# A change to a kernel

A Trainium2 kernel in raw Bass. Each change is traced through the code before it is run; then its result is given, and at the end why.

## The inputs

From the reference program:

~~~python
kernel_name = 'mk_perceiver_d1_seqx_r2_258c3a'
~~~

The reference program's inputs, by name, type and shape:

~~~text
x: float32 [16, 64, 512]
ctx_1024: float32 [16, 1601, 512]
mask_BxSxS2_ik1: int32 [16, 64, 1601]
L0_xattn_gamma: float32 [512]
L0_xattn_beta: float32 [512]
L0_attn_W_qkv: float32 [1536, 512]
L0_attn_W_out: float32 [512, 512]
L0_ffn_router_w: float32 [8, 512]
L0_ffn_expert_w1: float32 [8, 2048, 512]
L0_ffn_expert_w2: float32 [8, 512, 2048]
~~~

## The kernel

This version passes the check below. Parts that the changes do not touch are left out, as marked.

~~~python
from contextlib import ExitStack
import concourse.bass as bass
from concourse import mybir
ALU = mybir.AluOpType
ACT = mybir.ActivationFunctionType
AX = mybir.AxisListType
F32 = mybir.dt.float32
F32R = mybir.dt.float32r
I32 = mybir.dt.int32
P = 128
BATCH, SEQ, D = 16, 64, 512
T = 1601
TILES = BATCH * SEQ // P
KC = D // P
BLK = 512
CHUNKS = -(-T // P)
T_REST = T - (CHUNKS - 1) * P
NBLK = -(-T // BLK)
# ... lines 19 to 21 left out
WB, WBLK = 2 * FB, KC * BLK
# ... lines 23 to 28 left out
WIDTHS = (288, 320, 288, 272, 256, 248, 240, 240)
# ... lines 30 to 36 left out
TURN = 7
SCALE = float(D) ** -0.5
EPS = 1e-5
MASKED = -9000000000000000.0
LIMIT = 2.0 ** 53
# ... lines 42 to 51 left out
RESTS = 2
LAST = TILES - 1
def fill_order():
    for which in ("wq", "wk", "m"):
        for n in range(KC):
            yield which, 0, n
    for kind in ("xq", "rest0", "rest1"):
# ... lines 59 to 62 left out
    for kind in ("xq", "rest0", "rest1"):
# ... lines 64 to 69 left out
        for kind, t in (("logit", r - 3), ("xn", r - 2), ("qr", r), ("rank", r - 3), ("g", r - 2), ("s", r - 2),
                        ("u", r - 2), ("pt", r - 2), ("out", r - 2), ("xq", r + 1), ("rest0", r + 1),
                        ("rest1", r + 1), ("xr", r - 2)):
# ... lines 73 to 76 left out
    for kind, t in (("logit", LAST - 2), ("xn", LAST - 1), ("rank", LAST - 2), ("g", LAST - 1), ("s", LAST - 1),
                    ("u", LAST - 1), ("pt", LAST - 1), ("xn", LAST), ("out", LAST - 1), ("g", LAST),
                    ("s", LAST), ("pt", LAST), ("u", LAST), ("xr", LAST - 1), ("out", LAST),
                    ("logit", LAST - 1), ("xr", LAST), ("logit", LAST), ("rank", LAST - 1), ("rank", LAST)):
        yield kind, t, 0
FILLS = list(fill_order())
FILL = {key: i for i, key in enumerate(FILLS)}
# ... lines 84 to 90 stand in the diff
def copied_at(kind, t, n=0):
    i = FILL[kind, t, n]
    return ACTS[i], ACTS[:i + 1].count(ACTS[i])
def bank_at(kind, t, n=0):
    if kind == "wk":
        return n
    return NBLK + FILL[kind, t, n] % BANKS
def bank_before(kind, t, n=0):
# ... lines 99 to 106 left out
        self.engine, self.semaphore, self.before, self.n = engine, semaphore, 0, 0
    def then_next(self, instruction):
        instruction.then_inc(self.semaphore, 1)
        self.n += 1
        self.engine.wait_ge(self.semaphore, self.before + self.n)
    def enter(self, turn, per_turn):
        self.start = self.before + self.n
        self.before, self.n, self.per_turn = turn * per_turn + self.start, 0, per_turn
    def leave(self, turns):
        assert self.n == self.per_turn, self.n
        self.before, self.n = self.start + turns * self.per_turn, 0
# ... lines 118 to 128 left out
    def __init__(self, kind, turn=None):
        self.kind, self.turn, self.width = kind, turn, KINDS[kind]
# ... lines 131 to 136 left out
STATIC = [Window(kind) for kind in range(EXPERTS)]
# ... lines 138 to 155 left out
def build(nc, x, ctx_in, ctx_turned, mask, gamma, beta, w_qkv, w_out, w_router, w1, w2, consts, acc):
    tokens_x = nc.dram_tensor("tokens_x", (TOKENS + P, D), F32, kind="Internal").ap()
    slots_m = nc.dram_tensor("slots_m", (PLACES * P, ROW), F32, kind="Internal").ap()
    with ExitStack() as stack:
        def sb(name, shape, dt=F32):
            return stack.enter_context(nc.sbuf_tensor(name, shape, dt))
        def sem(name):
            return stack.enter_context(nc.semaphore(name))
# ... lines 164 to 167 left out
        xn_parts = sb("xn_parts", [P, 2, KC, P], F32R)
        own_space = sb("own_space", [P, 2 * P + KC * EXPERTS])
        row_no = sb("row_no", [P, PLACES], I32)[:]
        with nc.sbuf_tensor("arena", [P, 45704], F32) as arena:
            pass
        with (nc.sbuf_tensor("before_raw", [P, 13312], F32), nc.sbuf_tensor("w_raw_a", [P, 6, WBLK], F32) as w_raw_a,
              nc.sbuf_tensor("w_raw_b", [P, 2, WBLK], F32) as w_raw_b):
            pass
        with (nc.sbuf_tensor("before_values", [P, 2048], F32), nc.sbuf_tensor("values_high", [P, KC, D], F32R) as values_high):
# ... lines 177 to 183 stand in the diff
        high_c = sb("high_c", [P, 2, WBLK], F32R)
        h_ring = sb("h_ring", [P, RING, 2, WIDEST], F32R)
        yT = sb("yT", [P, KC, WIDEST])
        sb("gap", [P, 256])
        high_a = sb("high_a", [P, 2, WBLK], F32R)
        yb_space = sb("yb_space", [P, 2 * D])
        low_a = sb("low_a", [P, 6, WBLK], F32R)
        low_b = sb("low_b", [P, 2, WBLK], F32R)
        high_b = sb("high_b", [P, 4, WBLK], F32R)
# ... lines 193 to 197 left out
        def view(at, *dims):
            n = 1
            for d in dims:
                n *= d
            a = arena[:, at:at + n]
            if len(dims) == 2:
                a = a.rearrange("p (a b) -> p a b", a=dims[0])
            if len(dims) == 3:
                a = a.rearrange("p (a b c) -> p a b c", a=dims[0], b=dims[1])
            return a
# ... lines 208 to 210 left out
        me = cst[:, C_ME:C_ME + 1]
        spare = cst[:, C_SPARE:C_SPARE + 1]
# ... lines 213 to 233 stand in the diff
        raw_q, raw_k = [view(17408 + i * WBLK, KC, D) for i in range(2)]
        turned_q, turned_k = [view(21504 + i * WBLK, KC, D) for i in range(2)]
        turned_v = turned_q
        probT = view(37888, CHUNKS, P)
        nobody = view(37888, PLACES, ROW)
        xqT = view(39552, KC, P)
        xq = arena[:, 40064:40064 + D]
# ... lines 241 to 244 left out
        rest = [view(42632 + i * 2 * D, 2, D) for i in range(RESTS)]
        hot = [arena[:, 42632 + i * WIDTHS[0]:42632 + (i + 1) * WIDTHS[0]] for i in range(2)]
        zeros = arena[:, 43400:43400 + D]
        place_no = arena[:, 43912:43912 + WIDTHS[0]]
        place_no_i = arena[:, 43912 + WIDTHS[0]:43912 + 2 * WIDTHS[0]].bitcast(I32)
        yb = [yb_space[:, i * D:(i + 1) * D] for i in range(2)]
        xg = [rows_space[:, t, :] for t in range(3)]
# ... lines 252 to 258 stand in the diff
        top, negtop = small[:, 10:11], small[:, 12:14]
        rowsum, inv = small[:, 14:16], small[:, 16:17]
# ... lines 261 to 268 left out
        logit, logit2, tmp, rank = rt(EXPERTS), rt(EXPERTS), rt(EXPERTS), rt(EXPERTS)
# ... lines 270 to 272 left out
        both = [rt(EXPERTS) for _ in range(2)]
# ... lines 274 to 289 left out
        used = rt(1).bitcast(I32)
        hot_place = [rt(1) for _ in range(2)]
        more_e, more_at = rt(MORE).bitcast(I32), rt(MORE).bitcast(I32)
        assert at[0] <= 1120
        ps = stack.enter_context(nc.psum_tensor("ps", [P, 8 * BLK], F32))
        def bank(i, n=1):
            return ps[:, i * BLK:(i + n) * BLK]
# ... lines 297 to 302 stand in the diff
        ctx_last_here = [sem(f"ctx_last_here{b}") for b in range(NBLK - 1)]
        ctxT_here = [sem(f"ctxT_here{b}") for b in range(NBLK - 1)]
        rest_here = [sem(f"rest_here{i}") for i in range(RESTS)]
        mask_in = sem("mask_in")
        v_own, p_own = sem("v_own"), sem("p_own")
        xq_ready = sem("xq_ready")
        filled = sem("filled")
        copied = {True: sem("copied_by_act"), False: sem("copied_by_dve")}
        scored = sem("scored")
        bound_ready = sem("bound_ready")
# ... lines 313 to 358 left out
        def runs(j):
            return 0 <= j < TILES
        def carry_waits(dve):
            dve.memset(small[:, 20:21], 0.0)
        def carry_pool_waits(pool, own, column=22):
# ... lines 364 to 368 left out
        def wait_copied(eng, kind, t, n=0):
            act, count = copied_at(kind, t, n)
            eng.wait_ge(copied[act], count)
        @block.sync
        def _(sp):
# ... lines 374 to 382 left out
            def load_rest(p):
                for b in range(2):
                    sp.dma_start(rest[p % RESTS][0:T_REST, b, :], ctx_in[2 * p + b, (CHUNKS - 1) * P:T, :]
                                 ).then_inc(rest_here[p % RESTS], 16)
            def load_turned(p, blk):
                if p >= 1:
                    sp.wait_ge(scored, scored_at(p - 1, blk))
                for b in range(2):
# ... lines 391 to 399 stand in the diff
                sp.dma_start(acc[t * P:(t + 1) * P, :], tile_of(t)).then_inc(acc_set, 16)
            def store_token(t):
                sp.wait_ge(xn2_ready, t + 1)
                sp.dma_start(tokens_x[t * P:(t + 1) * P, :], xr[t % 2]).then_inc(x_out[t % 2], 16)
            for raw, first, here in ((raw_q, 0, wq_in), (raw_k, KC, wk_in)):
                for k in range(KC):
                    sp.dma_start(raw[:, k, :], w_qkv[:, (first + k) * D:(first + k + 1) * D]).then_inc(here[k], 16)
            sp.dma_start(res[:, 0:D], x[0:P, :]).then_inc(x_in, 16)
# ... lines 408 to 416 left out
            load_mask(1)
            for blk in range(NBLK - 1):
# ... lines 419 to 430 stand in the diff
                    sp.dma_start(res[:, 3 * D:].rearrange("p (t d) -> p t d", d=D),
# ... lines 432 to 439 stand in the diff
                        load_block(sp, 0, 2 * blk)
                        load_block(sp, 0, 2 * blk + 1)
                if runs(r - 2):
# ... lines 443 to 478 left out
                            load_block(sp, e, j)
        @block.gpsimd
        def _(pool):
# ... lines 482 to 491 stand in the diff
                pool.tensor_tensor(tile_of(j), tile_of(j), bet, ALU.add).then_inc(biased, 1)
            def places_kept(t):
# ... lines 494 to 497 left out
            def send(t):
                par = t % 2
                if 1 <= t < LAST:
                    places_kept(t)
                pool.wait_ge(gates_ready, t + 1)
                pool.wait_ge(pos_ready, t + 1)
                carry_pool_waits(pool, own)
                for n in range(TOP_K):
                    where = bass.IndirectOffsetOnAxis(ap=pos[par][:, n:n + 1], axis=0)
                    pool.indirect_dma_start(out=slots_m, out_offset=where, in_=meta[par][:, n, :], in_offset=None
                                            ).then_inc(sent, 16)
# ... lines 509 to 513 left out
            pool.wait_ge(gb_in, 32)
            add_bias(0)
            bounds(1)
# ... lines 517 to 526 stand in the diff
                pool.dma_start(ahead[ring][:, 0:n, :], slots_m[bass.ds(row, n * P), :].rearrange("(t p) d -> p t d", p=P)
                               ).then_inc(here, 16)
            def gather(w, ring):
                for t, (a, m) in enumerate(w.tiles):
                    carry_pool_waits(pool, rows, 27)
# ... lines 532 to 546 left out
            pool.wait_ge(pv_block, NBLK * TILES)
# ... lines 548 to 593 left out
        def _(pe):
            att_ps = bank(NBLK - 1)
            def open_fill(kind, t, n=0):
                if (prev := bank_before(kind, t, n)) is not None:
                    act, count = prev
                    pe.wait_ge(copied[act], count)
                return bank(bank_at(kind, t, n))
            def turn_pieces(kind, raw, here):
                for k in range(KC):
                    pe.wait_ge(here[k], 16)
                    for hc in range(KC):
                        mm = pe.transpose(bank(bank_at(kind, 0, hc))[:, k * P:(k + 1) * P], raw[:, k, hc * P:(hc + 1) * P],
                                          ident)
                        if k == KC - 1:
                            mm.then_inc(filled, 1)
            def turn_weights(kind, raw, hc):
                o = open_fill(kind, 0, hc)
                for k in range(KC):
                    mm = pe.transpose(o[:, k * P:(k + 1) * P], raw[:, k, hc * P:(hc + 1) * P], ident)
                mm.then_inc(filled, 1)
            def fold(kind, left, right):
                for m in range(KC):
                    o = open_fill(kind, 0, m)
                    for hc in range(KC):
                        if kind == "m" and m == 0:
                            wait_copied(pe, "wk", 0, hc)
                        mm = pe.matmul(o, left[:, hc, m * P:(m + 1) * P], right[:, hc, :],
                                       start=(hc == 0), stop=(hc == KC - 1))
                    mm.then_inc(filled, 1)
            def turn_rows(kind, t, rows):
                o = open_fill(kind, t)
                for k in range(KC):
                    mm = pe.transpose(o[:, k * P:(k + 1) * P], rows[:, k * P:(k + 1) * P], ident)
                mm.then_inc(filled, 1)
# ... lines 628 to 630 left out
            def turn_rest(p):
                pe.wait_ge(rest_here[p % RESTS], p // RESTS * 32 + 32)
                for b in range(2):
                    o = open_fill(f"rest{b}", p)
                    for k in range(KC):
                        mm = pe.transpose(o[:, k * P:k * P + T_REST], rest[p % RESTS][0:T_REST, b, k * P:(k + 1) * P],
                                          ident[0:T_REST, 0:T_REST])
                    mm.then_inc(filled, 1)
            def scores(p, blk):
# ... lines 640 to 644 left out
                for k in range(KC):
                    for b in range(2):
                        mm = pe.matmul(bank(blk)[64 * b:64 * b + 64, :], xqT[:, k, 64 * b:64 * b + 64],
                                       ctxT[blk][:, b, k, :], start=(k == 0), stop=(k == KC - 1))
                mm.then_inc(scored, 1)
            def rest_scores(p):
                wait_copied(pe, "rest1", p)
                o = open_fill("qr", p)
                for k in range(KC):
                    for b in range(2):
                        mm = pe.matmul(o[64 * b:64 * b + 64, 0:T_REST], xqT[:, k, 64 * b:64 * b + 64],
                                       ctxT_rest[:, b, k, :], start=(k == 0), stop=(k == KC - 1))
                mm.then_inc(filled, 1)
            def turn_prob(j):
                pe.wait_ge(exp_done, j + 1)
                for n, blk in enumerate(PV_ORDER):
# ... lines 661 to 667 stand in the diff
                n = PV_ORDER.index(blk)
                if n == 0 and j >= 1:
                    pe.wait_ge(att_read, j)
                wait_copied(pe, "p", j, n)
                if blk < NBLK - 1 and j == LAST:
                    pe.wait_ge(ctx_last_here[blk], 32)
                elif blk < NBLK - 1:
# ... lines 675 to 678 left out
                for c in chunks:
                    m = P if c < CHUNKS - 1 else T_REST
                    for b in range(2):
                        here = ctxb_last if j == LAST else ctxb
                        rows = here[blk][:, b, c % 4, :] if blk < NBLK - 1 else rest[j % RESTS][0:T_REST, b, :]
                        mm = pe.matmul(att_ps[64 * b:64 * b + 64, :], probT[0:m, c, 64 * b:64 * b + 64], rows,
                                       start=(n == 0 and c == chunks[0]),
                                       stop=(n == NBLK - 1 and c == chunks[-1]))
                mm.then_inc(pv_block, 1)
            def turn_first(t):
# ... lines 689 to 702 stand in the diff
                    for b in range(2):
                        q = slice(64 * b, 64 * b + 64)
# ... lines 705 to 711 stand in the diff
                    pe.matmul(o, high, values_high[:, k, :], start=(k == 0), stop=False)
                    pe.matmul(o, high, values_low[k], start=False, stop=False)
                    mm = pe.matmul(o, low, values_high[:, k, :], start=False, stop=(k == KC - 1))
                    if k == KC - 1:
                        mm.then_inc(filled, 1)
            def turn_own_probs(t):
                wait_copied(pe, "s", t)
                o = open_fill("pt", t)
                pe.transpose(o[:, 0:P], pr, ident).then_inc(filled, 1)
            def weigh(t):
# ... lines 722 to 724 left out
                pe.matmul(o, prT, uu, start=True, stop=True).then_inc(filled, 1)
# ... lines 726 to 728 left out
            def router(t):
# ... lines 730 to 733 left out
                for k in range(KC):
                    mm = pe.matmul(o[:, 0:EXPERTS], xrT[:, k, :], rw_sb[:, k, :], start=(k == 0), stop=(k == KC - 1))
                mm.then_inc(filled, 1)
            def ranks(t):
# ... lines 738 to 741 left out
                pe.matmul(o, before_me, both[par], start=False, stop=True).then_inc(filled, 1)
# ... lines 743 to 751 left out
            def hot_rows(t):
                pe.wait_ge(hot_ready, t - LAST + 2)
                for k in range(KC):
                    mm = pe.matmul(bank(k)[:, 0:WIDTHS[0]], xr[t % 2][:, k * P:(k + 1) * P], hot[t % 2],
                                   start=False, stop=(t == LAST))
                    if t == LAST:
                        mm.then_inc(x_turned, 1)
# ... lines 759 to 781 left out
            for r in range(1, TILES):
# ... lines 783 to 793 left out
                if r == 2:
                    for n in range(KC - 2, KC):
                        wait_copied(pe, "m", 0, n)
                    wait_copied(pe, "vo", 0, KC - 1)
# ... lines 798 to 850 left out
            def turn_x(w, t):
# ... lines 852 to 855 left out
                for k in range(KC):
                    mm = pe.transpose(o[:, k * P:k * P + m], xg[t][0:m, k * P:(k + 1) * P], ident[0:m, 0:m])
                mm.then_inc(x_turned, 1)
            def turn_y(w, t):
# ... lines 860 to 865 left out
                for d in range(KC):
                    mm = pe.transpose(bank(TURN)[0:m, d * P:(d + 1) * P], yT[:, d, a:a + m], ident)
                mm.then_inc(y_turned, 1)
            def up(w, c):
# ... lines 870 to 880 left out
                for k in range(KC):
                    cols = slice(k * BLK + q * P, k * BLK + (q + 1) * P)
                    pe.matmul(o, w_high[2 * f][:, cols], high[:, k, 0:w.width], start=(k == 0), stop=False)
                    pe.matmul(o, w_high[2 * f][:, cols], low[:, k, 0:w.width], start=False, stop=False)
                    mm = pe.matmul(o, w_low[2 * f][:, cols], high[:, k, 0:w.width], start=False, stop=(k == KC - 1))
                mm.then_inc(up_done, 1)
            def down(w, c, only=None):
# ... lines 888 to 898 left out
                if w.turned:
                    for d in range(KC):
                        o = bank(UP_BANKS + d)[:, 0:w.width]
                        cols = slice(q * BLK + d * P, q * BLK + (d + 1) * P)
                        pe.matmul(o, high[:, cols], h_high[:, 0:w.width], start=first, stop=False)
                        pe.matmul(o, high[:, cols], h_low[:, 0:w.width], start=False, stop=False)
                        mm = pe.matmul(o, low[:, cols], h_high[:, 0:w.width], start=False, stop=final)
                else:
                    cols = slice(q * BLK, (q + 1) * BLK)
                    for t, (a, m) in enumerate(w.tiles):
# ... lines 909 to 913 left out
                        mm = pe.matmul(o, h_low[:, a:a + m], high[:, cols], start=False, stop=final)
                        if final and w.kind == EXPERTS - 1 and t == 0:
                            mm.then_inc(first_tile_done, 1)
                if only != 0:
                    mm.then_inc(down_done, 1)
# ... lines 919 to 952 left out
        def _(act):
            def copy_fill(kind, t, dst, n=0, shown=None):
                act.wait_ge(filled, filled_at(kind, t, n))
                o = bank(bank_at(kind, t, n))
                act.copy(dst, shown(o) if shown else o).then_inc(copied[True], 1)
            def by_chunk(o):
                return o.rearrange("p (k t) -> p k t", k=KC)
            def copy_query(p):
                act.wait_ge(filled, filled_at("xq", p))
                act.mul(xqT, by_chunk(bank(bank_at("xq", p))), SCALE).then_inc(copied[True], 1)
# ... lines 963 to 965 left out
            def copy_probs(j):
                for n, blk in enumerate(PV_ORDER):
                    if blk < NBLK - 1:
                        copy_fill("p", j, probT[:, 4 * blk:4 * blk + 4, :], n, lambda o: o.rearrange("p (c q) -> p c q", c=4))
                    else:
                        copy_fill("p", j, probT[0:T_REST, CHUNKS - 1, :], n, lambda o: o[0:T_REST, 0:P])
            def load_rest(p):
                act.wait_ge(pv_block, summed_at(p - RESTS, NBLK - 1))
                for b in range(2):
                    act.dma_start(rest[p % RESTS][0:T_REST, b, :], ctx_in[2 * p + b, (CHUNKS - 1) * P:T, :]
# ... lines 976 to 982 stand in the diff
                if t == 0:
                    act.wait_ge(pr_clear, 1)
                else:
                    act.wait_ge(filled, filled_at("pt", t - 1))
                o = bank(bank_at("s", t))
                for b in range(2):
                    q = slice(64 * b, 64 * b + 64)
                    e = nc.scalar.activation(pr[q, 64 * b:64 * b + 64], o[q, 64 * b:64 * b + 64], ACT.Exp,
# ... lines 991 to 1000 stand in the diff
            def split_high(w, j):
                act.wait_ge(raw_here[j], w.at([1] * len(KINDS), 1) * 16)
                act.copy(w_high[j], w_raw[j]).then_inc(w_high_ready, 1)
            act.dma_start(ident, consts[:, C_ID:C_ID + P]).then_inc(id_in, 16)
            act.wait_ge(id_in, 16)
            act.copy(small[:, 26:27], ident[:, 0:1])
            for kind, dst in (("wq", turned_q), ("wk", turned_k)):
                for n in range(0, KC, 2):
                    copy_fill(kind, 0, dst[:, n, :], n)
            act.dma_start(cst[:, C_TRI:], consts[:, C_TRI:]).then_inc(cst_in, 16)
            act.dma_start(res[:, D:2 * D], x[P:2 * P, :]).then_inc(x1_in, 16)
# ... lines 1012 to 1019 stand in the diff
                copy_fill("wv", 0, turned_v[:, n, :], n)
            copy_query(1)
            copy_rest(1)
            exps(0)
            for n in range(KC):
                act.wait_ge(filled, filled_at("vo", 0, n))
                act.copy(values_high[:, n, :], bank(bank_at("vo", 0, n))).then_inc(vo_high, 1)
            act.wait_ge(zero_out, 16)
# ... lines 1028 to 1035 stand in the diff
                if runs(r - 2):
                    copy_fill("g", r - 2, gT, shown=by_chunk)
                if runs(r + 1):
                    load_rest(r + 1)
                if runs(r - 2):
                    own_exps(r - 2)
                    copy_fill("u", r - 2, uu)
                if runs(r + 1):
                    copy_query(r + 1)
                    copy_rest(r + 1)
                if runs(r - 2):
# ... lines 1047 to 1069 stand in the diff
            gate_exp(LAST)
            def gelu(w, c):
                act.wait_ge(up_done, w.at(PER_CHUNK, c + 1))
                wait_past(act, h_ready, w.at(PER_CHUNK, c - 1))
                nc.scalar.activation(hid[:, c % 2, 0:w.width], bank(c % UP_BANKS)[:, 0:w.width], ACT.Gelu).then_inc(gelu_done, 1)
            def high_h(w, c):
                act.wait_ge(gelu_done, w.at(PER_CHUNK, c + 1))
                wait_past(act, down_done, w.at(PER_CHUNK, c - RING + 1))
                act.copy(h_ring[:, c % RING, 0, 0:w.width], hid[:, c % 2, 0:w.width]).then_inc(h_high_ready, 1)
# ... lines 1079 to 1083 left out
            def keep_y(w):
                act.wait_ge(down_done, w.at(PER_CHUNK, FC))
                wait_past(act, y_turned, w.at(PER_TURNED_TILE))
                for d in range(2):
                    act.copy(yT[:, d, 0:w.width], bank(UP_BANKS + d)[:, 0:w.width]).then_inc(yT_by_act, 1)
            nc.scalar.activation(small[:, 26:27], half, ACT.Gelu)
            for k in range(KC):
                act.wait_ge(x_turned, k + 1)
                act.copy(xT_parts[0][0][:, k, 0:WIDTHS[0]], bank(k)[:, 0:WIDTHS[0]]).then_inc(x_high_ready, 1)
# ... lines 1093 to 1121 left out
        def _(dve):
# ... lines 1123 to 1145 left out
            def copy_fill(kind, n, dst):
                dve.wait_ge(filled, filled_at(kind, 0, n))
                dve.tensor_copy(dst, bank(bank_at(kind, 0, n))).then_inc(copied[False], 1)
            def queries(p):
                dve.wait_ge((x_in, x1_in, x2_in, x_rest_in)[min(p, 3)], 16)
                if p >= 1:
                    dve.wait_ge(filled, filled_at("xq", p - 1))
# ... lines 1153 to 1171 stand in the diff
                own.then_next(dve.reciprocal(inv, rowsum[:, j % 2:j % 2 + 1]))
                dve.wait_ge(pv_block, j * NBLK + NBLK)
                moments(bank(NBLK - 1))
                own.then_next(dve.tensor_scalar(var, mv[:, 1:2], inv, inv, ALU.mult, ALU.mult))
                rsqrt(var)
                own.then_next(dve.tensor_tensor(rstd, rstd, inv, ALU.mult))
                if j == 0:
                    dve.wait_ge(filled, filled_at("vo", 0, KC - 1))
                else:
                    dve.wait_ge(filled, filled_at("xn", j - 1))
                dve.scalar_tensor_tensor(out=att, in0=bank(NBLK - 1), scalar=mv[:, 0:1], in1=gam,
                                         op0=ALU.subtract, op1=ALU.mult).then_inc(att_read, 1)
                dve.wait_ge(att_read, j + 1)
                dve.wait_ge(biased, j + 1)
                dve.scalar_tensor_tensor(out=tile_of(j), in0=att, scalar=rstd, in1=tile_of(j),
                                         op0=ALU.mult, op1=ALU.add).then_inc(res1, 1)
            def first_norm(t):
                dve.wait_ge(res1, t + 1)
                if t == 0:
                    dve.wait_ge(filled, filled_at("vo", 0, KC - 1))
                if t >= 1:
                    dve.wait_ge(filled, filled_at("xn", t - 1))
                normalize(xn, tile_of(t)).then_inc(xn_ready, 1)
            def tops(t):
                dve.wait_ge(filled, filled_at("s", t))
# ... lines 1197 to 1200 left out
                dve.tensor_scalar(own_negtop, own_top, -SCALE, None, ALU.mult).then_inc(top_ready, 1)
# ... lines 1202 to 1204 left out
            def copy_pt(t):
                own_sums(t)
                dve.wait_ge(filled, filled_at("pt", t))
# ... lines 1208 to 1213 stand in the diff
                dve.wait_ge(filled, filled_at("out", t))
                dve.scalar_tensor_tensor(out=tile_of(t), in0=bank(bank_at("out", t)), scalar=own_inv,
                                         in1=tile_of(t), op0=ALU.mult, op1=ALU.add).then_inc(copied[False], 1)
                wait_copied(dve, "out", t)
                if t >= 2:
                    dve.wait_ge(filled, filled_at("xr", t - 2))
                    dve.wait_ge(x_out[t % 2], t // 2 * 16)
                normalize(xr[t % 2], tile_of(t)).then_inc(xn2_ready, 1)
            def route_first(t):
                par = t % 2
                dve.wait_ge(filled, filled_at("logit", t))
                dve.tensor_copy(logit, bank(bank_at("logit", t))[:, 0:EXPERTS]).then_inc(copied[False], 1)
                wait_copied(dve, "logit", t)
                src = logit
                for n in range(TOP_K):
                    own.then_next(dve.tensor_reduce(best[:, n:n + 1], src, AX.X, ALU.max))
                    if n == 1:
                        dve.tensor_tensor(ratio[par], best[:, 1:2], best[:, 0:1], ALU.subtract).then_inc(ratio_set, 1)
# ... lines 1232 to 1240 left out
                dve.tensor_tensor(cum[t + 1], cum[t], both[par], ALU.add).then_inc(picked, 1)
            def gates(t):
# ... lines 1243 to 1249 left out
                dve.tensor_tensor(meta[par][:, 1, 0:1], ratio[par], meta[par][:, 0, 0:1], ALU.mult).then_inc(gates_ready, 1)
            def route_second(t):
                par = t % 2
                dve.wait_ge(filled, filled_at("rank", t))
                dve.tensor_tensor(rank, bank(bank_at("rank", t))[:, 0:EXPERTS], room_row, ALU.add).then_inc(copied[False], 1)
                wait_copied(dve, "rank", t)
# ... lines 1256 to 1259 left out
            def hot_places(t):
                par = t % 2
                dve.wait_ge(filled, filled_at("rank", t))
                own.then_next(dve.scalar_tensor_tensor(out=hot_place[par], in0=bank(bank_at("rank", t))[:, 0:1], scalar=1.0,
                                                       in1=both[par][:, 0:1], op0=ALU.add, op1=ALU.mult))
                dve.tensor_scalar(hot[par], place_no, hot_place[par], None, ALU.is_equal).then_inc(hot_ready, 1)
            def split_low(w, j):
                dve.wait_ge(w_high_ready, w.at(PER_BLOCK, j + 1))
                dve.tensor_tensor(w_low[j], w_raw[j], w_high[j].bitcast(F32), ALU.subtract).then_inc(w_ready, 1)
# ... lines 1269 to 1273 left out
            dve.tensor_scalar(nobody[:, :, 1].bitcast(I32), row_no, float(TOKENS), None, ALU.add
                              ).then_inc(table_set, 1)
            dve.memset(pr, 0.0).then_inc(pr_clear, 1)
            own.then_next(dve.memset(cum[0], 0.0))
            for kind, dst in (("wq", turned_q), ("wk", turned_k)):
# ... lines 1279 to 1286 stand in the diff
            for p in range(EXPERTS):
                own.then_next(dve.memset(capacity[:, p:p + 1], float(WIDTHS[p])))
            queries(1)
            softmax(0)
            for n in range(KC):
                dve.wait_ge(vo_high, n + 1)
                dve.tensor_tensor(values_low[n], bank(bank_at("vo", 0, n)), values_high[:, n, :].bitcast(F32), ALU.subtract
                                  ).then_inc(copied[False], 1)
            for r in range(1, TILES):
# ... lines 1296 to 1303 stand in the diff
                if runs(r + 1):
                    queries(r + 1)
                if runs(r - 2):
# ... lines 1307 to 1334 left out
            for k in range(KC):
                dve.wait_ge(x_high_ready, k + 1)
                dve.tensor_tensor(xT_parts[0][1][:, k, 0:WIDTHS[0]], bank(k)[:, 0:WIDTHS[0]],
                                  xT_parts[0][0][:, k, 0:WIDTHS[0]].bitcast(F32), ALU.subtract).then_inc(x_ready, 1)
# ... lines 1339 to 1343 left out
            def count_order():
# ... lines 1345 to 1356 left out
                dve.tensor_scalar(row_i, order_f, float(ROOM * P), None, ALU.mult).then_inc(order_ready, 1)
# ... lines 1358 to 1389 left out
            def low_h(w, c):
                dve.wait_ge(h_high_ready, w.at(PER_CHUNK, c + 1))
                dve.tensor_tensor(h_ring[:, c % RING, 1, 0:w.width], hid[:, c % 2, 0:w.width],
                                  h_ring[:, c % RING, 0, 0:w.width].bitcast(F32), ALU.subtract).then_inc(h_ready, 1)
# ... lines 1394 to 1498 left out
~~~

## The check

Each version is built for the chip and then run in the instruction-level simulator with its race detector on. The run must end, and the outputs must be finite and agree with the reference within bounds. A version can fail by a data race, a semaphore race, a deadlock, NaN or inf, wrong values, a read of memory that it has not written, or a refusal by the build. The simulator fills memory that was never written with NaN and refuses most reads of bytes that still belong to an earlier tile.

## Change 1, to the kernel above

~~~diff
--- before.py
+++ after.py
@@ -84,7 +84,7 @@
 def by_act(kind, t, n):
     if kind == "pt":
         return t == LAST - 1
-    return n % 2 == 0 if kind in ("wq", "wk", "m") else kind not in ("vo", "out", "qr", "logit", "rank")
+    return n % 2 == 0 if kind in ("wq", "wk") else kind not in ("m", "vo", "out", "qr", "logit", "rank")
 ACTS = [by_act(kind, t, n) for kind, t, n in FILLS]
 def filled_at(kind, t, n=0):
     return FILL[kind, t, n] + 1
@@ -177,7 +177,13 @@
             pass
         with (nc.sbuf_tensor("before_low0", [P, 7680], F32), nc.sbuf_tensor("values_low0", [P, D], F32R) as values_low0):
             pass
-        with (nc.sbuf_tensor("before_low1", [P, 40576], F32), nc.sbuf_tensor("values_low1", [P, D], F32R) as values_low1):
+        with nc.sbuf_tensor("scores_high", [P, KC, D], F32R) as scores_high:
+            pass
+        with (nc.sbuf_tensor("before_scores", [P, 11394], F32), nc.sbuf_tensor("scores_low0", [P, 3, D], F32R) as scores_low0):
+            pass
+        with (nc.sbuf_tensor("before_scores3", [P, 40576], F32), nc.sbuf_tensor("scores_low3", [P, D], F32R) as scores_low3):
+            pass
+        with (nc.sbuf_tensor("before_low1", [P, 5632], F32), nc.sbuf_tensor("values_low1", [P, D], F32R) as values_low1):
             pass
         with (nc.sbuf_tensor("before_low2", [P, 44680], F32), nc.sbuf_tensor("values_low2", [P, 2, D], F32R) as values_low2):
             pass
@@ -213,21 +219,19 @@
         expert_key = cst[:, C_EXP:C_EXP + EXPERTS]
         room_at = cst[:, C_ROOM:C_ROOM + EXPERTS]
         slot_no = cst[:, C_SLOT:C_END].rearrange("p (s e) -> p s e", e=EXPERTS)
-        scores_w = view(0, KC, D)
+        scores_low = [scores_low0[:, 0, :], scores_low0[:, 1, :], scores_low0[:, 2, :], scores_low3[:]]
         values_low = [values_low1[:], values_low2[:, 0, :], values_low2[:, 1, :], values_low0[:]]
         xn = arena[:, 4096:4608]
         xnT = view(4608, KC, P)
         gT = view(5120, KC, P)
-        uu = arena[:, 5632:6144]
+        uu = arena[:, 5120:5632]
         xr = [arena[:, 6144 + i * D:6144 + (i + 1) * D] for i in range(2)]
         xrT = view(7168, KC, P)
         raw_v, raw_out = [view(4096 + i * WBLK, KC, D) for i in range(2)]
         pr, prT = own_space[:, 0:P], own_space[:, P:2 * P]
         rw_sb = own_space[:, 2 * P:].rearrange("p (k e) -> p k e", k=KC)
-        mask_sb = arena[:, 8192:8192 + T].bitcast(I32)
-        bound = arena[:, 9793:9793 + T]
-        prob = arena[:, 11394:11394 + T]
-        prob_by_row = prob[:, 0:T - T_REST].rearrange("q (b p c) -> q b c p", p=P, c=BLK // P)
+        prob = [arena[:, 8192 + i * T:8192 + (i + 1) * T] for i in range(2)]
+        prob_by_row = [both[:, 0:T - T_REST].rearrange("q (b p c) -> q b c p", p=P, c=BLK // P) for both in prob]
         ctxb = [view(13312 + i * 4096, 2, 4, D) for i in range(NBLK - 1)]
         ctxT = [view(25600 + i * 4096, 2, KC, BLK) for i in range(NBLK - 1)]
         ctxb_last = [view(25600 + i * 4096, 2, 4, D) for i in range(NBLK - 1)]
@@ -252,7 +256,7 @@
         xT_parts = [[xT[:, par, part, :].rearrange("p (k t) -> p k t", k=KC) for part in range(2)] for par in range(2)]
         w_raw = [w_raw_a[:, j, :] for j in range(6)] + [w_raw_b[:, j, :] for j in range(2)]
         w_low = [low_a[:, j, :] for j in range(6)] + [low_b[:, j, :] for j in range(2)]
-        w_high = ([high_a[:, j, :] for j in range(2)] + [high_b[:, j, :] for j in range(4)]
+        w_high = ([high_a[:, 0, :], high_b[:, 0, :], high_a[:, 1, :]] + [high_b[:, j, :] for j in range(1, 4)]
                   + [high_c[:, j, :] for j in range(2)])
         stats, mv, rstd = small[:, 0:6], small[:, 6:8], small[:, 8:9]
         var, half = small[:, 9:10], small[:, 18:19]
@@ -297,6 +301,7 @@
         x_in, x1_in, x2_in, x_rest_in = sem("x_in"), sem("x1_in"), sem("x2_in"), sem("x_rest_in")
         id_in, cst_in, gb_in = sem("id_in"), sem("cst_in"), sem("gb_in")
         wq_in, wk_in = [[sem(f"{name}_in{k}") for k in range(KC)] for name in ("wq", "wk")]
+        m_high = sem("m_high")
         vo_high, xn_high, xn_split = sem("vo_high"), sem("xn_high"), sem("xn_split")
         wv_in, wo_in, rw_in = sem("wv_in"), sem("wo_in"), sem("rw_in")
         ctx_here = [sem(f"ctx_here{b}") for b in range(NBLK - 1)]
@@ -391,9 +396,9 @@
                     sp.dma_start(ctxT[blk][:, b, :, :], ctx_turned[2 * p + b, :, LOADED_TURNED - 1 - blk, :, :]
                                  ).then_inc(ctxT_here[blk], 16)
             def load_mask(p):
-                if p >= 1:
-                    sp.wait_ge(bound_ready, p)
-                sp.dma_start(mask_sb, mask[p * P:(p + 1) * P, :]).then_inc(mask_in, 16)
+                if p >= 2:
+                    sp.wait_ge(filled, filled_at("p", p - 2, NBLK - 1))
+                sp.dma_start(prob[p % 2].bitcast(I32), mask[p * P:(p + 1) * P, :]).then_inc(mask_in, 16)
             def store_sum(t):
                 act, count = copied_at("out", t)
                 sp.wait_ge(copied[act], count)
@@ -419,12 +424,12 @@
                 load_turned(1, blk)
             load_ctx(0, 0)
             sp.dma_start(res[:, 2 * D:3 * D], x[2 * P:3 * P, :]).then_inc(x2_in, 16)
-            load_mask(2)
             sp.wait_ge(filled, filled_at("vo", 0, KC - 1))
             load_ctx(0, 1)
             load_ctx(0, 2)
             for r in range(1, TILES):
                 if runs(r + 1):
+                    load_mask(r + 1)
                     for blk in range(NBLK - 1):
                         load_turned(r + 1, blk)
                 if r == 1:
@@ -432,8 +437,6 @@
                                  x[3 * P:, :].rearrange("(t p) d -> p t d", p=P)).then_inc(x_rest_in, 16)
                 for blk in range(NBLK - 1):
                     load_ctx(r, blk)
-                    if blk == 0 and runs(r + 2):
-                        load_mask(r + 2)
                 if r == LAST:
                     for blk in range(NBLK - 1):
                         sp.wait_ge(pv_block, summed_at(LAST - 1, blk))
@@ -482,10 +485,9 @@
             own = Steps(pool, p_own)
             def bounds(p):
                 pool.wait_ge(mask_in, p * 16 + 16)
-                if p >= 1:
-                    wait_copied(pool, "qr", p - 1)
                 carry_pool_waits(pool, own)
-                pool.tensor_scalar(bound, mask_sb, 0, MASKED - LIMIT, ALU.is_equal, ALU.mult).then_inc(bound_ready, 1)
+                pool.tensor_scalar(prob[p % 2], prob[p % 2].bitcast(I32), 0, MASKED - LIMIT, ALU.is_equal, ALU.mult
+                                   ).then_inc(bound_ready, 1)
             def add_bias(j):
                 pool.wait_ge(xq_ready, j + 1)
                 carry_pool_waits(pool, own)
@@ -517,10 +519,10 @@
             pool.wait_ge(zero_out, 16)
             for r in range(1, TILES):
                 add_bias(r)
+                if runs(r - 3):
+                    send(r - 3)
                 if runs(r + 1):
                     bounds(r + 1)
-                if runs(r - 3):
-                    send(r - 3)
             rows = Steps(pool, row_steps)
             def table(w, row, ring, here):
                 n = len(w.tiles)
@@ -661,7 +663,7 @@
                     o = open_fill("p", j, n)
                     for c in range(4 * blk, min(4 * blk + 4, CHUNKS)):
                         m = P if c < CHUNKS - 1 else T_REST
-                        rows = prob_by_row[:, blk, c % 4, :] if blk < NBLK - 1 else prob[:, c * P:T]
+                        rows = prob_by_row[j % 2][:, blk, c % 4, :] if blk < NBLK - 1 else prob[j % 2][:, c * P:T]
                         mm = pe.transpose(o[0:m, (c % 4) * P:(c % 4 + 1) * P], rows, ident)
                     mm.then_inc(filled, 1)
             def sums(j, blk):
@@ -689,14 +691,22 @@
                 pe.wait_ge(xn_ready, t + 1)
                 turn_rows("xn", t, xn)
             def keys(t):
-                wait_copied(pe, "xn", t)
+                pe.wait_ge(xn_high, t + 1)
                 o = open_fill("g", t)
                 for hc in range(KC):
+                    cols = slice(hc * P, (hc + 1) * P)
                     for k in range(KC):
-                        mm = pe.matmul(o[:, hc * P:(hc + 1) * P], scores_w[:, k, hc * P:(hc + 1) * P], xnT[:, k, :],
-                                       start=(k == 0), stop=(k == KC - 1))
+                        pe.matmul(o[:, cols], scores_high[:, k, cols], xn_parts[:, 0, k, :], start=(k == 0), stop=False)
+                        pe.matmul(o[:, cols], scores_low[k][:, cols], xn_parts[:, 0, k, :], start=False, stop=False)
+                pe.wait_ge(xn_split, t + 1)
+                for hc in range(KC):
+                    cols = slice(hc * P, (hc + 1) * P)
+                    for k in range(KC):
+                        mm = pe.matmul(o[:, cols], scores_high[:, k, cols], xn_parts[:, 1, k, :],
+                                       start=False, stop=(k == KC - 1))
                 mm.then_inc(filled, 1)
             def own_scores(t):
+                wait_copied(pe, "xn", t)
                 wait_copied(pe, "g", t)
                 o = open_fill("s", t)
                 for k in range(KC):
@@ -705,7 +715,6 @@
                         mm = pe.matmul(o[q, q], gT[:, k, q], xnT[:, k, q], start=(k == 0), stop=(k == KC - 1))
                 mm.then_inc(filled, 1)
             def values(t, rows=range(KC)):
-                pe.wait_ge(xn_split, t + 1)
                 o = open_fill("u", t)
                 for k in rows:
                     high, low = xn_parts[:, 0, k, :], xn_parts[:, 1, k, :]
@@ -976,7 +985,7 @@
                                   ).then_inc(rest_here[p % RESTS], 16)
             def exps(j):
                 act.wait_ge(negtop_ready, j + 1)
-                nc.scalar.activation(prob, prob, ACT.Exp, bias=negtop[:, j % 2:j % 2 + 1], scale=1.0,
+                nc.scalar.activation(prob[j % 2], prob[j % 2], ACT.Exp, bias=negtop[:, j % 2:j % 2 + 1], scale=1.0,
                                      accum_out=rowsum[:, j % 2:j % 2 + 1]).then_inc(exp_done, 1)
             def own_exps(t):
                 act.wait_ge(top_ready, t + 1)
@@ -991,10 +1000,10 @@
                                              bias=own_negtop[q, :], scale=SCALE, accum_out=own_sum[q, :])
                 e.then_inc(copied[True], 1)
             def high_xn(t):
-                wait_copied(act, "xn", t)
+                act.wait_ge(filled, filled_at("xn", t))
                 if t >= 1:
                     act.wait_ge(filled, filled_at("u", t - 1))
-                act.copy(xn_parts[:, 0, :, :], xnT).then_inc(xn_high, 1)
+                act.copy(xn_parts[:, 0, :, :], by_chunk(bank(bank_at("xn", t)))).then_inc(xn_high, 1)
             def gate_exp(t):
                 act.wait_ge(ratio_set, t + 1)
                 nc.scalar.activation(ratio[t % 2], ratio[t % 2], ACT.Exp).then_inc(ratio_ready, 1)
@@ -1012,8 +1021,9 @@
             act.dma_start(gam, gamma.partition_broadcast(P)).then_inc(gb_in, 16)
             act.dma_start(bet, beta.partition_broadcast(P)).then_inc(gb_in, 16)
             act.dma_start(rw_sb, w_router.rearrange("p (k e) -> p k e", k=KC)).then_inc(rw_in, 16)
-            for n in range(0, KC, 2):
-                copy_fill("m", 0, scores_w[:, n, :], n)
+            for n in range(KC):
+                act.wait_ge(filled, filled_at("m", 0, n))
+                act.copy(scores_high[:, n, :], bank(bank_at("m", 0, n))).then_inc(m_high, 1)
             copy_query(0)
             copy_rest(0)
             for n in range(KC):
@@ -1028,8 +1038,8 @@
             for r in range(1, TILES):
                 copy_probs(r - 1)
                 if runs(r - 2):
+                    high_xn(r - 2)
                     copy_fill("xn", r - 2, xnT, shown=by_chunk)
-                    high_xn(r - 2)
                 if runs(r - 3):
                     gate_exp(r - 3)
                 exps(r)
@@ -1047,23 +1057,23 @@
                     copy_fill("xr", r - 2, xrT, shown=by_chunk)
             copy_probs(LAST)
             gate_exp(LAST - 2)
-            for j in range(2):
-                split_high(STATIC[0], j)
+            split_high(STATIC[0], 0)
+            high_xn(LAST - 1)
             copy_fill("xn", LAST - 1, xnT, shown=by_chunk)
-            high_xn(LAST - 1)
             copy_fill("g", LAST - 1, gT, shown=by_chunk)
             own_exps(LAST - 1)
             copy_fill("u", LAST - 1, uu)
             copy_fill("pt", LAST - 1, prT, shown=lambda o: o[:, 0:P])
             act.wait_ge(pv_block, NBLK * TILES)
+            high_xn(LAST)
             copy_fill("xn", LAST, xnT, shown=by_chunk)
-            high_xn(LAST)
-            split_high(STATIC[0], 2)
+            split_high(STATIC[0], 1)
             copy_fill("g", LAST, gT, shown=by_chunk)
             own_exps(LAST)
             copy_fill("u", LAST, uu)
             copy_fill("xr", LAST - 1, xrT, shown=by_chunk)
-            split_high(STATIC[0], 3)
+            for j in range(2, 4):
+                split_high(STATIC[0], j)
             act.wait_ge(filled, filled_at("logit", LAST - 1))
             copy_fill("xr", LAST, xrT, shown=by_chunk)
             gate_exp(LAST - 1)
@@ -1153,19 +1163,20 @@
                 normalize(xq, tile_of(p)).then_inc(xq_ready, 1)
             def softmax(j):
                 dve.wait_ge(bound_ready, j + 1)
-                if j >= 1:
-                    dve.wait_ge(filled, filled_at("p", j - 1, NBLK - 1))
+                row = prob[j % 2]
                 for a, b, blk in ((0, 2 * BLK, 1), (2 * BLK, 3 * BLK, 2)):
                     dve.wait_ge(scored, scored_at(j, blk))
-                    dve.scalar_tensor_tensor(out=prob[:, a:b], in0=bound[:, a:b], scalar=LIMIT, in1=ps[:, a:b],
+                    dve.scalar_tensor_tensor(out=row[:, a:b], in0=row[:, a:b], scalar=LIMIT, in1=ps[:, a:b],
                                              op0=ALU.add, op1=ALU.min).then_inc(masked, 1)
+                    if blk == 1 and runs(j - 2):
+                        low_xn(j - 2)
                 dve.wait_ge(filled, filled_at("qr", j))
-                dve.scalar_tensor_tensor(out=prob[:, 3 * BLK:T], in0=bound[:, 3 * BLK:T], scalar=LIMIT,
+                dve.scalar_tensor_tensor(out=row[:, 3 * BLK:T], in0=row[:, 3 * BLK:T], scalar=LIMIT,
                                          in1=bank(bank_at("qr", j))[:, 0:T_REST], op0=ALU.add, op1=ALU.min
                                          ).then_inc(copied[False], 1)
                 dve.wait_ge(masked, j * 2 + 2)
                 wait_copied(dve, "qr", j)
-                own.then_next(dve.tensor_reduce(top, prob, AX.X, ALU.max))
+                own.then_next(dve.tensor_reduce(top, row, AX.X, ALU.max))
                 dve.tensor_scalar(negtop[:, j % 2:j % 2 + 1], top, -1.0, None, ALU.mult).then_inc(negtop_ready, 1)
             def attended(j):
                 dve.wait_ge(exp_done, j + 1)
@@ -1208,6 +1219,7 @@
                 dve.tensor_copy(prT, bank(bank_at("pt", t))[:, 0:P]).then_inc(copied[False], 1)
             def low_xn(t):
                 dve.wait_ge(xn_high, t + 1)
+                wait_copied(dve, "xn", t)
                 dve.tensor_tensor(xn_parts[:, 1, :, :], xnT, xn_parts[:, 0, :, :].bitcast(F32), ALU.subtract
                                   ).then_inc(xn_split, 1)
             def second_norm(t):
@@ -1279,8 +1291,10 @@
                 for n in range(1, KC, 2):
                     copy_fill(kind, n, dst[:, n, :])
             queries(0)
-            for n in range(1, KC, 2):
-                copy_fill("m", n, scores_w[:, n, :])
+            for n in range(KC):
+                dve.wait_ge(m_high, n + 1)
+                dve.tensor_tensor(scores_low[n], bank(bank_at("m", 0, n)), scores_high[:, n, :].bitcast(F32), ALU.subtract
+                                  ).then_inc(copied[False], 1)
             dve.wait_ge(cst_in, 16)
             own.then_next(dve.tensor_copy(token, me))
             own.then_next(dve.tensor_scalar(room_row, room_at, float(ROOM * P) / TOKENS, None, ALU.mult))
@@ -1296,8 +1310,6 @@
                 if runs(r - 3):
                     route_first(r - 3)
                 softmax(r)
-                if runs(r - 2):
-                    low_xn(r - 2)
                 if runs(r - 3):
                     gates(r - 3)
                     route_second(r - 3)
~~~

### Trace

1. The diff, in order.
- `by_act`: all four "m" fills are now on DVE's copied count.
- Overlays: new `scores_high`, `scores_low0`, `scores_low3`; `values_low1` moves from 40576 to 5632.
- Views: `scores_w` removed; `uu` moves to 5120; `mask_sb` and `bound` go; `prob` becomes two buffers at 8192 and 9793.
- `w_high`: entries 1 and 2 swap homes.
- New semaphore `m_high`.
- SP: `load_mask` loses its `bound_ready` wait, waits on `filled` from p=2, and moves in the loop.
- Pool: `bounds` works in place, loses the `qr` wait, and goes after `send`.
- PE: `turn_prob` picks `prob[j % 2]`; `keys` uses high/low products; `own_scores` waits for "xn"; `values` loses `xn_split`.
- ACT: `exps`, `high_xn`, m copies, order of `high_xn` and splits.
- DVE: `softmax` in place with `low_xn` inside; `low_xn` waits for "xn"; m low parts.

2. Overlay addresses, in floats from the arena base. `scores_high` is 0..2048 and `values_high` 2048..4096. `prob` is 8192..9793 and 9793..11394. `scores_low0` is about 11394..12930, below `ctxb` at 13312. `scores_low3` is 40576..41088, above `xq`, which ends at 40576, and inside the old `values_low1` home. `values_low1` at 5632..6144 lies inside `raw_v` (4096..6144), but the wv turns precede the vo fold on PE, and DVE writes it only after `vo_high`. No live overlap appears.

3. Does `uu` at 5120 destroy `gT`? `copy_fill("u", t, uu)` waits for fill "u", which follows "s", the last reader of `gT`. The next `gT` write waits for g(t+1), and "out" t precedes it in both the loop list and the tail list. MATMULs complete in program order by the Trainium skill's TensorE page. Closed.

4. `w_high` homes. `high_c` starts at 0 and takes 4096. The offsets fit `RING` = 4: `h_ring` ends at 6656, `yT` at 7936, `gap` at 8192, `high_a` at 12288, `yb_space` at 13312, and `low_a` then coincides with `w_raw_a`. The `RING` line is left out, so this is an inference from the layout. `high_a[:, 0]` is 8192..10240, free after `copy_probs(LAST)`. `high_a[:, 1]` is 10240..12288 and overlaps `scores_low0`; its copy now follows `copy_fill("g", LAST, ...)`, after the last `keys`. `high_b[:, 0]` overlaps `ctxb_last`; its copy follows `act.wait_ge(pv_block, NBLK * TILES)`. The writes are ordered.

5. Can the later `split_high(STATIC[0], 1)` deadlock? It now follows `copy_fill("xn", LAST, ...)`, which needs DVE's `first_norm(LAST)`. If DVE runs its second `split_low` before that, the two wait on each other. The DVE tail is in left-out lines 1307 to 1334, so this stays open and carries no verdict.

6. The m fills. ACT waits for m n, copies high and increments `m_high` to n+1. DVE waits for that, subtracts, and increments `copied[False]`. PE's reuse of the bank goes through `copied_at`, recomputed from `ACTS`. The r == 2 waits for n = 2 and 3 now both read DVE's count, and the n = 3 write implies all four high copies. DVE reads one PSUM tensor and one SBUF tensor, which is legal. No cycle shows.

7. The xn path. `high_xn(t)` waits for xn(t) and u(t-1), reads PSUM, and then the same FIFO engine copies `xnT` and releases the bank. `low_xn(t)` waits for both `xn_high` and "xn". `keys(t)` waits for `xn_high`, then `xn_split`; u(t-1) done implies the previous `xn_split`, so `xnT` and `xn_parts` are free. `values(t)` comes after `keys(t)` on PE, which covers its removed wait. In `softmax(r)`, `low_xn(r-2)` follows scored block 1; where PE puts `scores(r, 1)` relative to `keys(r-2)` is partly left out. The g fill comes after the qr fill, and no printed line shows a cycle.
The accumulation in `keys` over four column ranges needs care: each hc starts with `start=(k == 0)`, which clears `has_written` for the whole bank and quadrants. The low-part loop comes after all four hc loops, with `start=False`. When hc=1 starts, the bits of hc=0's columns are cleared; likewise hc=3's start clears columns 0..383.

8. Consequence of that order: the later loop `pe.matmul(..., xn_parts[:, 1, k, :], start=False, ...)` first meets cleared bits on columns 0..383. By the Trainium skill's PSUM page, a matmul without `first_mm` overwrites where the bit is clear. At hc=0, k=0 the product of `scores_high` with the low part replaces the whole high sum; k=1..3 then add to it. Only columns 384..511 (hc=3) keep their high sum. The old `keys` finished each hc before the next start, so it was safe.
The case t=0 gives `gT[:, 0..2, :]` holding only low-part products, small rounding residues, in place of the keys. `own_scores` then sums mostly one quarter of the features. This is finite and far from the reference, on every schedule. The chip raises no error for it, and the simulator follows the written-bits.

9. Mask loads. `load_mask(0)` and `load_mask(1)` both increment `mask_in` by 16, and neither waits now. `bounds(0)` waits for `mask_in` >= 16. The old `sp.wait_ge(bound_ready, p)` put mask 0's consumption before mask 1's issue. Now both can be in flight, and the DMA page says queue order is not completion order, and that two DMAs in flight on one semaphore can meet a wait by mixing their increments. Do the left-out SP lines 408 to 416 order them? A wait on `mask_in` or on something after `bounds(0)` would, and none is printed.
The same holds for masks 1 and 2: `load_mask(2)` waits for p(0), which implies `bounds(0)` but not mask 1's arrival. `bounds(1)` waiting for 32 can be met by mask 2's increments. This pair is shown wholly by printed lines: nothing on the way to p(0) needs mask 1, since PE reaches p(0) from `exp_done` 1, and `softmax(0)` needs only `bound_ready` 1.

10. Reuse of `prob`: `load_mask(p)` waits for filled p(p-2), after PE's last read of that buffer. In-place `bounds`, `softmax` and `exps` are chained by `bound_ready`, `masked`, `copied` and `negtop_ready`. The buffers are sound; only the shared count is not.

11. Weighing. Two faults stand. The `mask_in` count is ambiguous from the first tiles, in setup, and the race detector meets it before any output is compared. The overwritten key sums in `keys` are certain but appear only as values at the end. The `split_low` question stays open. The forecast is a semaphore race on `mask_in`, with wrong values behind it if the detector accepts the count.

Verdict before the run: it fails with a semaphore race (chance of passing: 4 in 100).

### Result

The version failed with a semaphore race.

~~~text
SemaphoreRace: Pool (I-642) waits for semaphore $133 mask_in >= 16, which can be met by SP (I-63) (incremented it to 16) and also by SP (I-76) (incremented it to 32): on hardware the wait may pass after either.
~~~

## Trying a fix

Step 9 found it: I-642 is `bounds(0)` waiting for `mask_in` 16, with I-63 and I-76 the loads of masks 0 and 1. Each load must follow its predecessor's completion. Step 8's cleared bits in `keys` also need mending: one `start` for the bank.

~~~diff
--- before.py
+++ after.py
@@ -397,4 +397,6 @@
                                  ).then_inc(ctxT_here[blk], 16)
             def load_mask(p):
+                if p >= 1:
+                    sp.wait_ge(mask_in, p * 16)
                 if p >= 2:
                     sp.wait_ge(filled, filled_at("p", p - 2, NBLK - 1))
@@ -697,5 +699,6 @@
                     cols = slice(hc * P, (hc + 1) * P)
                     for k in range(KC):
-                        pe.matmul(o[:, cols], scores_high[:, k, cols], xn_parts[:, 0, k, :], start=(k == 0), stop=False)
+                        pe.matmul(o[:, cols], scores_high[:, k, cols], xn_parts[:, 0, k, :],
+                                  start=(hc == 0 and k == 0), stop=False)
                         pe.matmul(o[:, cols], scores_low[k][:, cols], xn_parts[:, 0, k, :], start=False, stop=False)
                 pe.wait_ge(xn_split, t + 1)
~~~

Every increment of `mask_in` now comes after those that an earlier wait counts, so no wait on it is ambiguous. The added SP wait needs only a DMA already issued, so it closes no cycle. In `keys` the single `start` leaves clear bits for the other column ranges, whose first product overwrites and whose later ones add. What remains is the unseen DVE tail, where `split_low` may wait on the moved `split_high`, and the tighter overlays. Chance of passing: 77 in 100.

The patched version stopped with an error in the simulator.

~~~text
RuntimeError: I-1654: start=False matmul into ps outside an open accumulation group in that PSUM bank (none started, already stopped, or the data belongs to another group): missing start=True?
~~~

### A second try, on top of the first

The run got past the `mask_in` race; the first patch fell short in `keys`. The message refuses matmul I-1654, with `start=False`, because its bank has no fitting open group. It names only `ps`; the code points to `keys`, the only matmul code patched. There one `start` served four column ranges, while `stop=(k == KC - 1)` in the low-part loop came once for each `hc`. So the second range's low product met a stopped group or, if groups are kept by range, its high product met one never started. The message does not say which. The repair must open, fill and stop each range's group before the next `start`. Nesting both loops in one `hc` loop does this in either case and also prevents the cleared bits of step 8. The `xn_split` wait stays behind the first range's high products.

~~~diff
--- before.py
+++ after.py
@@ -699,10 +699,8 @@
                     cols = slice(hc * P, (hc + 1) * P)
                     for k in range(KC):
-                        pe.matmul(o[:, cols], scores_high[:, k, cols], xn_parts[:, 0, k, :],
-                                  start=(hc == 0 and k == 0), stop=False)
+                        pe.matmul(o[:, cols], scores_high[:, k, cols], xn_parts[:, 0, k, :], start=(k == 0), stop=False)
                         pe.matmul(o[:, cols], scores_low[k][:, cols], xn_parts[:, 0, k, :], start=False, stop=False)
-                pe.wait_ge(xn_split, t + 1)
-                for hc in range(KC):
-                    cols = slice(hc * P, (hc + 1) * P)
+                    if hc == 0:
+                        pe.wait_ge(xn_split, t + 1)
                     for k in range(KC):
                         mm = pe.matmul(o[:, cols], scores_high[:, k, cols], xn_parts[:, 1, k, :],
~~~

Each column range now forms one complete group of twelve products, opened and stopped before the next range starts, as the old `keys` did. A later `start` clears only the bits of finished ranges and leaves their data. The wait count and the single `filled` increment are unchanged, so no semaphore total moves. The remaining risk is what this refusal may have hidden: the unseen DVE tail against the moved `split_high`, and left-out users of the moved overlays. Chance of passing: 84 in 100.

The patched version passed the check.

The pass confirms both repairs together. The `mask_in` repair did not pass with the first form of `keys`, the new `keys` was not run without it, and the patched version was not run on a chip. It cures both faults but adds order: load p waits for load p - 1, so two mask loads never overlap, and three ranges' high products now wait for `xn_split`. "Each load must follow its predecessor's completion" is too strong: a semaphore per buffer would do. So is "must open, fill and stop each range's group": on the chip one group over the whole bank would also sum rightly.

## Why change 1 failed

A wait for at least 16 is safe from a later load's increment only if that increment is ordered after the wait or after the increments it counts. Before the change, `sp.wait_ge(bound_ready, p)` supplied that order.

On hardware the data could be wrong: the Trainium skill's DMA page says that two DMAs in flight on one semaphore can fill each other's count, with stale partitions observed on trn2. `bounds(0)` could then convert mask words not yet landed.

The second fault is in `keys`. By the skill's PSUM page, a `start` clears the written-bits of the whole bank in the quadrants written, and a product without it overwrites where they are clear. The simulator also refuses a `start=False` product without an open group. A `stop` has no observable effect on the chip, so that refusal is the simulator's rule. By the same page the first patch's flags would already have summed rightly on the chip, so in `keys` the second patch only satisfies the simulator and mends nothing further for a chip.

The trace in hindsight. Step 9 decided it. The result settles its doubt about the left-out SP lines: nothing there ordered the two loads. Its second pair, masks 1 and 2, is not shown wholly by printed lines, as step 9 says: the place of p(0) on PE is in left-out lines, and the message does not name that pair. Steps 7 and 8 named a second fault, the bits cleared before the low-part loop; the first run stopped before showing its values, and the patched version finishes each column range before the next `start`. Step 11's claim that this fault appears only as values at the end was not borne out: the simulator also checks accumulation groups, and might have refused those products first. Step 4 inferred `RING`, and step 5's deadlock question rested on left-out DVE lines; the pass leaves no deadlock there in the simulator.

To carry over. When a change removes the wait that kept one DMA in flight per semaphore, as in double-buffering a load, check whether the next load's increments can meet the wait meant for the earlier one; give each slot its own semaphore and recount its thresholds, or hold the next load until the earlier one has landed.
